# A change to a kernel

A Trainium2 kernel in raw Bass. Each change is traced through the code before it is run; then its result is given, and at the end why.

## The inputs

From the reference program:

~~~python
kernel_name = 'mk_flamingo_gated_d4_seqx_r8_492d82'
~~~

The reference program's inputs, by name, type and shape:

~~~text
x: float32 [4, 512, 128]
ctx_1024: float32 [4, 77, 128]
mask_BxS2_bk0: bool [4, 77]
mask_BxS2_ff1: float32 [4, 77]
mask_Bx1xSxS2_ik1: int32 [4, 1, 512, 77]
g_xattn: float32 [4]
g_ffn: float32 [4]
L0_xattn_ln_x_g: float32 [128]
L0_xattn_ln_x_b: float32 [128]
L0_xattn_ln_l_g: float32 [128]
L0_xattn_ln_l_b: float32 [128]
L0_xattn_q_gamma: float32 [64]
L0_xattn_k_gamma: float32 [64]
L0_xattn_W_q: float32 [128, 128]
L0_xattn_W_kv: float32 [128, 256]
L0_xattn_W_out: float32 [128, 128]
L0_xattn_b_out: float32 [128]
L0_ffn_Wg: float32 [128, 8]
L0_ffn_bg: float32 [8]
L0_ffn_W0: float32 [8, 128, 512]
L0_ffn_b0: float32 [8, 512]
L0_ffn_W1: float32 [8, 128, 512]
L0_ffn_b1: float32 [8, 512]
L0_ffn_W2: float32 [8, 512, 128]
L0_ffn_b2: float32 [8, 128]
L1_xattn_Wq: float32 [128, 128]
L1_xattn_bq: float32 [128]
L1_xattn_Wk: float32 [128, 128]
L1_xattn_bk: float32 [128]
L1_xattn_Wv: float32 [128, 128]
L1_xattn_bv: float32 [128]
L1_xattn_Wo: float32 [128, 128]
L1_xattn_bo: float32 [128]
L1_ffn_router_w: float32 [128, 8]
L1_ffn_router_b: float32 [8]
L1_ffn_w1: float32 [8, 128, 512]
L1_ffn_b1: float32 [8, 512]
L1_ffn_w2: float32 [8, 512, 128]
L1_ffn_b2: float32 [8, 128]
L2_xattn_Wq: float32 [128, 128]
L2_xattn_bq: float32 [128]
L2_xattn_Wk: float32 [128, 128]
L2_xattn_bk: float32 [128]
L2_xattn_Wv: float32 [128, 128]
L2_xattn_bv: float32 [128]
L2_xattn_Wp: float32 [128, 128]
L2_xattn_bp: float32 [128]
L2_ffn_W_fc: float32 [512, 128]
L2_ffn_ln_w: float32 [512]
L2_ffn_ln_b: float32 [512]
L2_ffn_W_proj: float32 [128, 512]
L3_xattn_Wq: float32 [128, 128]
L3_xattn_bq: float32 [128]
L3_xattn_Wk: float32 [128, 128]
L3_xattn_bk: float32 [128]
L3_xattn_Wv: float32 [128, 128]
L3_xattn_bv: float32 [128]
L3_xattn_Wo: float32 [128, 128]
L3_xattn_bo: float32 [128]
L3_ffn_w_gate: float32 [352, 128]
L3_ffn_w_up: float32 [352, 128]
L3_ffn_w_down: float32 [128, 352]
~~~

## The kernel

This version passes the check below. Parts that the changes do not touch are left out, as marked.

~~~python
from contextlib import ExitStack
import numpy as np
import concourse.bass as bass
from concourse import mybir
F32 = mybir.dt.float32
# ... lines 6 to 11 stand in the diff
B, S, D = 4, 512, 128
CTX = 77
P = 128
TB = S // P
NT = B * TB
T = B * S
H0, DH0 = 2, 64
H, DH = 16, 8
E, HID = 8, 512
HC = HID // P
I3 = 352
CAP = 256
# ... lines 24 to 28 left out
WIN = 3
FIRST_HEAD = [min(P * c // CTX, H - WIN) for c in range(RC)]
# ... lines 31 to 36 stand in the diff
COL = {}
for _name, _n in [("lnx_g", 1), ("lnx_b", 1), ("lnl_g", 1), ("lnl_b", 1), ("q_gamma", 1), ("k_gamma", 1),
# ... lines 39 to 43 left out
MAT = {n: i for i, n in enumerate(
    ["wq0", "wk0", "wv0", "wo0", "wq1", "wk1", "wv1", "wo1", "wq2", "wk2", "wv2", "wo2", "wq3", "wk3", "wv3", "wo3",
# ... lines 46 to 57 stand in the diff
        def sem(name):
            return ctx.enter_context(nc.semaphore(name))
        ps = ctx.enter_context(nc.psum_tensor("ps", [P, 8, 512], F32))
        x = sb("x", [P, NT, D])
        cols = sb("cols", [P, NCOL])
        rows = sb("rows", [P, NROW])
# ... lines 64 to 69 left out
        wa = sb("wa", [P, E, HID])
        wb = sb("wb", [P, E, HID])
# ... lines 72 to 78 stand in the diff
        vc0 = sb("vc0", [CTX, B, D])
        kT = sb("kT", [P, 3, B, CTX])
# ... lines 81 to 91 left out
        tg = sb("tg", [P, 8])
# ... lines 93 to 98 left out
        xn = sb("xn", [P, TB, D])
        xnT = sb("xnT", [P, S])
        xnT1 = sb("xnT1", [P, B, S])
# ... lines 102 to 116 left out
        gact = sb("gact", [P, 2, S])
        hg = sb("hg", [P, 2, S])
# ... lines 119 to 130 stand in the diff
        rT = wc[:, 0:5, :, :].rearrange("p a b c -> p (a b c)").rearrange("p (t c q) -> p t c q", t=2, c=RC)
        qT = sb("qT", [P, S])
# ... lines 133 to 148 left out
        def col(name, j=0, p=P):
            a = COL[name][0] + j
            return cols[0:p, a:a + 1]
# ... lines 152 to 154 left out
        def mat(name):
            return mats[:, MAT[name], :]
        ident = mat("ident")
        def bank(k, n=512, p=P):
            return ps[0:p, k, 0:n]
        ld_x = [sem(f"ld_x{b}") for b in range(B)]
        ld_ctx, ld_small, ld_mats = sem("ld_ctx"), sem("ld_small"), sem("ld_mats")
# ... lines 162 to 166 left out
        xn_ready, xT_ready, xnT_ready = sem("xn_ready"), sem("xT_ready"), sem("xnT_ready")
        pre_pe, pre_dve, pre_act, pre_pool = sem("pre_pe"), sem("pre_dve"), sem("pre_act"), sem("pre_pool")
        pre_var, pre_rstd = sem("pre_var"), sem("pre_rstd")
        kbd_ready = sem("kbd_ready")
        out_ready = sem("out_ready")
        a0 = {n: sem("a0_" + n) for n in ["qkv", "qkvc", "ss", "rs", "qkn", "qkT", "qkTc", "s", "mx", "p", "pT",
                                          "pTv", "pTa", "pv", "on", "oT", "oTc", "y"]}
        moe = [{n: sem(f"moe{m}_" + n) for n in ["lg", "top", "e", "cb", "cT", "cTc", "b2", "h", "g", "hg",
# ... lines 175 to 180 stand in the diff
        f3 = {n: sem("f3_" + n) for n in ["h", "t", "u", "q", "T", "Tc", "yt"]}
        block = ctx.enter_context(nc.Block())
        def wait(eng, s, value):
            if isinstance(value, int) and value <= 0:
                return
            eng.wait_ge(s, value)
# ... lines 187 to 206 left out
        def after(s, b, last):
            return (s, b + 1) if not last else (s + 1, 0)
# ... lines 209 to 211 left out
        def _(sp):
# ... lines 213 to 220 left out
            sp.dma_start(e1w1[:, :, :], e1_w1_in).then_inc(ld_moe1, 16)
            sp.dma_start(e1w2[:, :, :, :], e1_w2_in).then_inc(ld_moe1, 16)
            sp.dma_start(raw[:, 0:HID], fc_in).then_inc(ld_late, 16)
            sp.dma_start(raw[:, HID:2 * HID].rearrange("p (c d) -> p c d", c=HC), proj_in).then_inc(ld_late, 16)
            sp.dma_start(raw[:, 2 * HID:2 * HID + 6 * D].rearrange("p (t n) -> p t n", t=2), gu_in)\
# ... lines 226 to 231 stand in the diff
        @block.gpsimd
        def _(pool):
            steps = Steps(pool, pool_step)
            def power(n, ready, done, count, at=0):
                wait(pool, ready, count)
                pool.tensor_tensor(rstd[:, at:at + n], ve[:, at:at + n], mhalf[:, at:at + n], ALU.pow)\
                    .then_inc(done, 1)
            def build_kbd(l, b):
                pool.tensor_tensor(kbd_h[:, bass.ds(b * H, H), :],
                                   kT[:, l - 1, b, :].unsqueeze(1).to_broadcast([P, H, CTX]),
                                   hmask[:, :].unsqueeze(2).to_broadcast([P, H, CTX]), ALU.mult)\
                    .then_inc(kbd_ready, 1)
# ... lines 244 to 249 stand in the diff
            for b in range(B):
# ... lines 251 to 293 left out
            plain(1)
# ... lines 295 to 300 stand in the diff
                power(1, f2["v"], f2["r"], b * TB + (i + 1), at=8 + i)
# ... lines 302 to 314 left out
        def _(pe):
            def transpose_xn(s, b):
                pe.wait_ge(xn_ready, b + (s * B + 1))
                k = b + s * B
                if not (isinstance(k, int) and k == 0):
                    pe.wait_ge(xnT_ready, k)
                for i in range(TB):
                    ins = pe.transpose(ps[:, 7, i * P:(i + 1) * P], xn[:, i, :], ident)
                ins.then_inc(xT_ready, 1)
            def over(main):
                over_batches(pe, None, main)
# ... lines 326 to 443 left out
            def logits(m, b):
                for i in range(TB):
                    ins = pe.matmul(ps[:, 6, i * E:(i + 1) * E], xnT[:, i * P:(i + 1) * P], wr[:, m * E:(m + 1) * E],
                                    start=True, stop=True)
                ins.then_inc(moe[m]["lg"], 1)
            def experts(m, b, last):
                a = moe[m]
                nu = E * HC
                w_up, w_dn, src = (wa, wc, xnT) if m == 0 else (e1w1, e1w2, None)
                rhs = xnT[:, :] if m == 0 else xnT1[:, bass.ds(b, 1), :].rearrange("p a s -> p (a s)")
                def up(u):
                    e, c = u // HC, u % HC
                    if u >= 2:
                        pe.wait_ge(a["hg"], b * nu + (u - 1))
                    ins = pe.matmul(bank(u % 2), w_up[:, e, c * P:(c + 1) * P], rhs, start=True, stop=True)
                    if m == 0:
                        ins = pe.matmul(bank(2 + u % 2), wb[:, e, c * P:(c + 1) * P], rhs, start=True, stop=True)
                    ins.then_inc(a["h"], 1)
                def bias_rows():
                    pe.wait_ge(a["cb"], b + 1)
                    src_w = comb
                    for i in range(TB):
                        ins = pe.transpose(ps[0:E, 6, i * P:(i + 1) * P], comb[:, i, :], ident)
# ... lines 467 to 473 stand in the diff
                if m == 1:
                    pe.wait_ge(a["cb"], b + 1)
                for u in range(nu):
                    e, c = u // HC, u % HC
                    if u + 1 < nu:
                        up(u + 1)
                    if u == 3:
                        bias_rows()
                    if m == 0 and last:
                        late_weights(u)
                    if u == nu - 2 and m == 0:
                        transpose_xn(*after(1, b, last))
                    if u == nu - 2 and m == 1 and last:
                        transpose_xn(4, 0)
                    pe.wait_ge(a["hg"], b * nu + (u + 1))
                    if c == 0 and e >= 2:
                        pe.wait_ge(a["acc"], b * E + (e - 1))
                    for i in range(TB):
                        ins = pe.matmul(ps[:, 4 + e % 2, i * P:(i + 1) * P], hg[:, u % 2, i * P:(i + 1) * P],
                                        w_dn[:, e, c, :], start=(c == 0 and i == 0), stop=(c == HC - 1),
                                        skip_group_check=True)
                    ins.then_inc(a["y"], 1)
            def late_weights(u):
                if u == 7:
                    pe.wait_ge(lw_dve, 1)
                    pe.matmul(ps[:, 7, 0:2], mat("ones"), small[:, 0, 0:2], start=True, stop=True).then_inc(lw_pe, 1)
# ... lines 500 to 518 left out
                    pe.wait_ge(lw_act, 2)
            def moe0(b, last):
                pe.wait_ge(xnT_ready, b + (B + 1))
                logits(0, b)
                experts(0, b, last)
            pe.wait_ge(ld_moe0, 48)
            over(moe0)
            def attention(s, l):
                a = att[l]
                def queries(b):
                    pe.wait_ge(xnT_ready, b + (s * B + 1))
                    pe.matmul(bank(7), mat(f"wq{l}"), xnT[:, :], start=True, stop=True).then_inc(a["q"], 1)
# ... lines 531 to 585 left out
            def route1(b, last):
                pe.wait_ge(xnT_ready, b + (3 * B + 1))
                logits(1, b)
                if not last:
# ... lines 590 to 611 stand in the diff
                    pe.wait_ge(xnT_ready, b + (5 * B + 1))
                wait(pe, f2["g"], b * TB + (i - 1))
# ... lines 614 to 670 left out
        def _(act):
            act.dma_start(rows[:, :], rows_in).then_inc(ld_small, 16)
            act.dma_start(cols[:, :], cols_in).then_inc(ld_small, 16)
            act.dma_start(hmask[:, :], hmask_in).then_inc(ld_small, 16)
            act.dma_start(vmask[:, :, :], vmask_in).then_inc(ld_small, 16)
# ... lines 676 to 687 stand in the diff
                else:
                    act.activation(xnT[:, :], bank(7), ACT.Copy).then_inc(xnT_ready, 1)
            def over(main):
                over_batches(act, None, main)
            act.wait_ge(ld_small, 9 * 16)
# ... lines 693 to 712 left out
            for h in range(H0):
                ins = act.activation(kc0[:, h, :, :].rearrange("p b k -> p (b k)"), bank(0, B * CTX), ACT.Copy,
                                     scale=kgam[:, 1 + h:2 + h])
# ... lines 716 to 751 left out
            def copy_oT(b, a):
                act.wait_ge(a["oT"], b + 1)
                act.activation(oT[:, :], bank(4), ACT.Copy).then_inc(a["oTc"], 1)
            copy_xT(0, 0)
            for i in range(TB):
                copy_qkv(0, i, i)
            over(att0)
            def copy_combT(m, b):
                act.wait_ge(moe[m]["cT"], b + 1)
                act.activation(combT[:, :], ps[0:E, 6, :], ACT.Copy).then_inc(moe[m]["cTc"], 1)
            def late_weights(u):
                if u == 22:
                    act.wait_ge(lw_pe, 3)
                    for t in range(2):
                        ins = act.activation(guT[:, t, :], ps[:, 6 + t, 0:I3], ACT.Copy)
# ... lines 767 to 772 left out
            def moe0(b, last):
                a = moe[0]
                act.wait_ge(a["top"], b + 1)
                act.activation(small[:, 4, 0:TB], small[:, 3, 0:TB], ACT.Exp).then_inc(a["e"], 1)
                for u in range(E * HC):
                    if u == 3:
                        copy_combT(0, b)
                    if last:
                        late_weights(u)
                    act.wait_ge(a["h"], b * E * HC + (u + 1))
                    if u >= 2:
                        act.wait_ge(a["hg"], b * E * HC + (u - 1))
# ... lines 785 to 788 left out
            def attention(s, l):
                a = att[l]
                scale = DH ** -0.5 if l == 3 else 1.0
# ... lines 792 to 821 left out
            def route1(b, last):
                if not last:
                    copy_xT(3, b + 1)
# ... lines 825 to 842 stand in the diff
                wait(act, f2["T"], b * TB + (i - 1))
                act.activation(gact[:, i % 2, :], bank(i % 2), ACT.Gelu).then_inc(f2["g"], 1)
            def ffn2(b, last):
                for i in range(TB):
                    act.wait_ge(f2["T"], b * TB + (i + 1))
# ... lines 848 to 883 left out
        def _(dve):
# ... lines 885 to 912 left out
            def ln_a(s, b):
                stats(lambda i: tile(b, i), TB).then_inc(ln_var, 1)
            def ln_b(s, b):
# ... lines 916 to 921 stand in the diff
                    steps(ins)
                    stats(lambda i: xn[:, i, :], TB).then_inc(ln0_var, 1)
                    return
                if s == 7:
                    steps(ins)
                    f = xn[:, :, :].rearrange("p a d -> p (a d)")
                    n = TB * D // BLK
                    ins = quantise(f, f, n, qz[:, :], qe[:, :], small[:, 5, 0:n], small[:, 6, 0:n], small[:, 7, 0:n])
                ins.then_inc(xn_ready, 1)
# ... lines 931 to 935 left out
            def over(main):
                over_batches(V, steps, main)
            def residual(b, y, gate, l):
                steps(V.scalar_tensor_tensor(out=xb(b), in0=y.rearrange("p (i d) -> p i d", i=TB), scalar=gate,
                                             in1=xb(b), op0=ALU.mult, op1=ALU.add))
                if l is not None:
                    steps(V.tensor_tensor(xb(b), xb(b), resc[:, l:l + 1, :].to_broadcast([P, TB, D]), ALU.add))
# ... lines 943 to 949 left out
                ins = V.tensor_scalar(acc[:, l - 1, :], mat("ones"), col(f"bv{l}"), None, ALU.mult)
# ... lines 951 to 1058 left out
            ln_b(0, 0)
            ln_c(0)
            lengths(0)
            scale_qk(0)
            over(att0)
            def combine(m, b, last, w):
                a = moe[m]
                nu = E * HC
                def gather(e):
                    V.wait_ge(a["y"], b * nu + (e * HC + HC))
                    for i in range(TB):
                        ins = V.scalar_tensor_tensor(out=acc[:, i, :], in0=ps[:, 4 + e % 2, i * P:(i + 1) * P],
                                                     scalar=w(i, e), in1=acc[:, i, :], op0=ALU.mult, op1=ALU.add)
                    steps(ins)
                    V.sem_inc(a["acc"], 1)
                def start():
                    V.wait_ge(a["b2"], b + 1)
                    steps(V.tensor_copy(acc[:, :, :].rearrange("p i d -> p (i d)"), bank(6)))
                for u in range(nu):
                    e, c = u // HC, u % HC
                    if u == 4:
                        start()
                    if u == 12 and (m == 0 or last):
                        ln_a(*(after(1, b, last) if m == 0 else (4, 0)))
                    if u == 14 and (m == 0 or last):
                        ln_b(*(after(1, b, last) if m == 0 else (4, 0)))
                    if m == 0 and last:
                        late_weights(u)
                    if m == 0:
                        V.wait_ge(a["g"], b * nu + (u + 1))
                        if u >= 2:
                            V.wait_ge(a["y"], b * nu + (u - 1))
                        V.scalar_tensor_tensor(out=hg[:, u % 2, :], in0=bank(u % 2), scalar=col("b0", u),
                                               in1=gact[:, u % 2, :], op0=ALU.add, op1=ALU.mult).then_inc(a["hg"], 1)
                    if c == 1 and e >= 1:
                        gather(e - 1)
                gather(E - 1)
                residual(b, acc[:, :, :].rearrange("p i d -> p (i d)"), tg[:, 4 + m:5 + m], None)
            def logits(m, b):
                V.wait_ge(moe[m]["lg"], b + 1)
                r = row("bg" if m == 0 else "br")
                steps(V.tensor_tensor(small[:, 1, 0:TB * E].rearrange("p (i e) -> p i e", e=E),
# ... lines 1101 to 1103 left out
            def moe0(b, last):
# ... lines 1105 to 1118 left out
                iota = row("iota").unsqueeze(1).to_broadcast([P, TB, E])
                ix = small[:, 5, 0:2 * TB].rearrange("p (i k) -> p i k", k=2)
# ... lines 1121 to 1125 left out
                    ins = V.tensor_tensor(t[k], t[k], small[:, 7 + k, 0:TB].unsqueeze(2).to_broadcast([P, TB, E]),
                                          ALU.mult)
                steps(ins)
# ... lines 1129 to 1134 stand in the diff
                    V.wait_ge(ld_late, 64)
                    V.tensor_reduce(small[:, 0, 0:2], w, AX.X, ALU.add, apply_absolute_value=True).then_inc(lw_dve, 1)
# ... lines 1137 to 1149 left out
                        ins = V.tensor_scalar(osb[:, c, :], mat("ones"), col("ln_b", c), None, ALU.mult)
# ... lines 1151 to 1164 left out
            def attention(s, l):
# ... lines 1166 to 1183 left out
                                V.sem_inc(a["sb"], 1)
# ... lines 1185 to 1224 left out
                V.sem_inc(a["x"], 1)
# ... lines 1226 to 1228 left out
            def route1(b, last):
# ... lines 1230 to 1241 stand in the diff
                steps(V.reciprocal(small[:, 6, 0:TB], small[:, 5, 0:TB]))
                steps(V.tensor_tensor(sc1[:, bass.ds(b * TB, TB), :], ex,
# ... lines 1244 to 1286 stand in the diff
                steps(V.bn_stats(st2[:, i, :], gact[:, i % 2, :]))
                steps(V.bn_aggr(mv2[:, i, :], st2[:, i, :]))
                V.tensor_scalar(ve[:, 8 + i:9 + i], mv2[:, i, 1:2], LN_EPS, None, ALU.add).then_inc(f2["v"], 1)
# ... lines 1290 to 1332 left out
def constants():
    ident = np.eye(P, dtype=np.float32)
    ones = np.ones((P, P), np.float32)
    lower = np.triu(np.ones((P, P), np.float32), 1)
# ... lines 1337 to 1342 left out
def lay_out(a):
    ident, ones, lower, hmask, vmask = constants()
    n = {k: np.asarray(v) for k, v in a.items()}
    c = {
        "lnx_g": n["L0_xattn_ln_x_g"], "lnx_b": n["L0_xattn_ln_x_b"], "lnl_g": n["L0_xattn_ln_l_g"],
        "lnl_b": n["L0_xattn_ln_l_b"], "q_gamma": np.tile(n["L0_xattn_q_gamma"], H0),
        "k_gamma": np.tile(n["L0_xattn_k_gamma"], H0), "ln_w": n["L2_ffn_ln_w"], "ln_b": n["L2_ffn_ln_b"],
# ... lines 1350 to 1361 left out
        m[f"w{k}3"] = n[f"L3_xattn_W{k}"]
# ... lines 1363 to 1369 stand in the diff
    gu = np.stack([np.pad(n[f"L3_ffn_w_{k}"], pad).reshape(3, P, D).transpose(1, 0, 2).reshape(P, 3 * D)
                   for k in ("gate", "up")], 1)
    return {
        "x": n["x"].reshape(B, TB, P, D).transpose(0, 2, 1, 3),
        "ctx": n["ctx_1024"].transpose(1, 0, 2),
        "mask0": np.tile(n["mask_BxS2_bk0"].reshape(1, -1), (P, 1)),
        "mask3": n["mask_Bx1xSxS2_ik1"].reshape(B, TB, P, CTX).transpose(2, 0, 1, 3).reshape(P, NT, CTX),
        "cols": cols, "rows": rows, "mats": mats, "hmask": hmask, "vmask": vmask,
        "wr": np.concatenate([n["L0_ffn_Wg"], n["L1_ffn_router_w"]], 1),
# ... lines 1379 to 1384 stand in the diff
def kernel(**inputs):
# ... lines 1386 to 1388 left out
    arrays = {f"{k}_dram": np.ascontiguousarray(v) for k, v in lay_out(inputs).items()}
# ... lines 1390 to 1395 stand in the diff
~~~

## The check

Each version is built for the chip and then run in the instruction-level simulator with its race detector on. The run must end, and the outputs must be finite and agree with the reference within bounds. A version can fail by a data race, a semaphore race, a deadlock, NaN or inf, wrong values, a read of memory that it has not written, or a refusal by the build. The simulator fills memory that was never written with NaN and refuses most reads of bytes that still belong to an earlier tile.

## Change 1, to the kernel above

~~~diff
--- before.py
+++ after.py
@@ -6,6 +6,7 @@
 U32 = mybir.dt.uint32
 I32 = mybir.dt.int32
 U8 = mybir.dt.uint8
+BF16 = mybir.dt.bfloat16
 ALU = mybir.AluOpType
 ACT = mybir.ActivationFunctionType
 AX = mybir.AxisListType
@@ -31,6 +32,8 @@
 CHUNK_ROWS = [min(P, ROWS - P * c) for c in range(RC)]
 NEG = -3.4028234663852886e38
 BITS = 30
+SLOT_TILES = CAP // P
+NV = 5
 VW = WIN * (DH + 1)
 BLK = 16
 C3 = [(0, 128), (128, 128), (256, 96)]
@@ -46,12 +49,12 @@
      "ident", "ones", "lower"])}
 ROW = {}
 for _name, _n in [("bo0", D), ("bo1", D), ("bo2", D), ("bo3", D), ("g", 8), ("bg", E), ("br", E), ("iota", E),
-                  ("mask1", B * CTX)]:
+                  ("mask1", B * CTX), ("slots", CAP)]:
     ROW[_name] = (max([a + n for a, n in ROW.values()], default=0), _n)
 NROW = max(a + n for a, n in ROW.values())
 def flamingo_kernel(nc, x_in, ctx_in, mask0_in, mask3_in, cols_in, rows_in, mats_in, hmask_in, vmask_in, wr_in,
                     e0_w0_in, e0_w1_in, e0_w2_in, e0_b2_in, e1_w1_in, e1_w2_in, e1_b2_in,
-                    fc_in, proj_in, gu_in, down_in, out):
+                    ids_in, fc_in, proj_in, gu_in, down_in, xn_rows, y_rows, out):
     with ExitStack() as ctx:
         def sb(name, shape, dt=F32):
             return ctx.enter_context(nc.sbuf_tensor(name, shape, dt))
@@ -72,7 +75,7 @@
         wc = sb("wc", [P, E, HC, D])
         e1w1 = sb("e1w1", [P, E, HID])
         e1w2 = sb("e1w2", [P, E, HC, D])
-        b2s = sb("b2s", [E, 2, D])
+        b2s = sb("b2s", [E, D])
         ctxs = sb("ctxs", [CTX, B, D])
         ctxT = sb("ctxT", [P, B, CTX])
         kc0 = sb("kc0", [P, H0, B, CTX])
@@ -119,12 +122,29 @@
         small = sb("small", [P, 12, 32])
         eqs = sb("eqs", [P, NT * E])
         gts = sb("gts", [P, NT * E])
-        thr = sb("thr", [P, 4, E], U32)
+        thr = sb("thr", [P, 10, E], U32)
         idx8 = sb("idx8", [P, TB, 8], U32)
         top8 = sb("top8", [P, TB, 8])
         comb = sb("comb", [P, TB, E])
         combT = sb("combT", [E, S])
         acc = sb("acc", [P, TB, D])
+        xg = xnT1[:, :, :].rearrange("p b (i d) -> p (b i) d", i=TB)
+        wa_f = wa[:, :, :].rearrange("p e n -> p (e n)")
+        onehot = wb[:, :, :].rearrange("p e n -> p (e n)").bitcast(BF16)\
+            .rearrange("p (t j n) -> p t j n", t=2, j=NT)
+        y_slots = wa_f[:, 0:E * CAP].rearrange("p (n d) -> p n d", d=D)
+        xgT = wa_f[:, E * CAP:E * CAP + 2 * CAP].rearrange("p (t n) -> p t n", t=2)
+        b2_row = wa_f[0:1, E * CAP + 2 * CAP:E * CAP + 2 * CAP + E * D]
+        hid = wc[:, 0:4, :, :].rearrange("p a b c -> p (a b c)").rearrange("p (t c n) -> p t c n", t=2, c=HC)
+        y_load = wc[:, 4:8, :, :].rearrange("p a b c -> p (a b) c")
+        reach = wa_f[:, 0:3 * NT * E].rearrange("p (k e t) -> p k e t", k=3, e=E)
+        ids = sb("ids", [P, NT, 2])
+        spare = wa_f[:, E * CAP + 2 * CAP + E * D:]
+        slot = spare[:, 0:NT * E].rearrange("p (t e) -> p t e", e=E)
+        known = spare[:, NT * E:NT * E + NT * E * NV // 2].bitcast(BF16).rearrange("p (t e v) -> p t e v", e=E, v=NV)
+        iota_s = sb("iota_s", [P, CAP], BF16)
+        slot_row = sb("slot_row", [P, E, SLOT_TILES], U32)
+        slot_w = sb("slot_w", [P, E, SLOT_TILES])
         sc1 = sb("sc1", [P, NT, E])
         wsel = sb("wsel", [P, NT, E])
         sc_sb = wb[:, 0:6, :].rearrange("p a b -> p (a b)")[:, 0:2 * ROWS].rearrange("p (t r) -> p t r", t=2)
@@ -175,6 +195,10 @@
                                                  "y", "acc"]} for m in range(2)]
         att = [None] + [{n: sem(f"att{l}_" + n) for n in ["q", "qc", "s", "sb", "mx", "sub", "t", "p", "pv", "on",
                                                           "oT", "oTc", "y", "x"]} for l in (1, 2, 3)]
+        x1 = {n: sem("x1_" + n) for n in ["rows", "zero", "b2", "oh", "iv", "ix", "T", "Tc", "h", "hr", "y", "ys",
+                                          "added"]}
+        x1_got = [sem(f"x1_got{k}") for k in range(2)]
+        ld_y = [sem(f"ld_y{b}") for b in range(B)]
         tk_cnt, tk_tot, tk_eq, tk_rank, tk_done = (sem("tk_" + n) for n in ["cnt", "tot", "eq", "rank", "done"])
         lw_dve, lw_pe, lw_act = sem("lw_dve"), sem("lw_pe"), sem("lw_act")
         f2 = {n: sem("f2_" + n) for n in ["h", "g", "v", "r", "n", "T", "Tc", "yt"]}
@@ -226,6 +250,16 @@
                 .then_inc(ld_late, 16)
             sp.dma_start(oT[:, 0:I3], down_in).then_inc(ld_late, 16)
             for b in range(B):
+                sp.wait_ge(xn_ready, 3 * B + b + 1)
+                sp.dma_start(xn_rows[b * S:(b + 1) * S, :].rearrange("(i p) d -> p i d", p=P), xn[:, :, :])\
+                    .then_inc(x1["rows"], 16)
+                if b == 0:
+                    sp.dma_start(b2_row, e1_b2_in.rearrange("(a e) d -> a (e d)", a=1)).then_inc(x1["b2"], 16)
+            sp.wait_ge(x1["added"], E * SLOT_TILES * 16)
+            for b in range(B):
+                sp.dma_start(y_load[:, b * TB:(b + 1) * TB, :],
+                             y_rows[b * S:(b + 1) * S, :].rearrange("(i p) d -> p i d", p=P)).then_inc(ld_y[b], 16)
+            for b in range(B):
                 sp.wait_ge(out_ready, b + 1)
                 sp.dma_start(out[b], x[:, TB * b:TB * b + TB, :]).then_inc(stored, 16)
             sp.wait_ge(stored, 16 * B)
@@ -244,6 +278,9 @@
             def ln(s, b):
                 power(TB, ln_var, ln_rstd, s * B + b + 1)
             steps(pool.memset(mhalf[:, :], -0.5))
+            steps(pool.memset(hg[:, 0, 0:D], 0.0))
+            pool.dma_start(y_rows.rearrange("(t p) d -> p t d", p=P), hg[:, 0:1, 0:D].to_broadcast([P, NT, D]))\
+                .then_inc(x1["zero"], 16)
             pool.memset(ve[:, :], 1.0).then_inc(pre_pool, 1)
             pool.memset(kbd[:, B * ROWS:], 0.0)
             pool.wait_ge(pre_act, 2)
@@ -295,6 +332,26 @@
             attention(2, 1)
             with pool.Fori(0, B - 1) as b:
                 ln(3, b + 1)
+            pool.wait_ge(x1["rows"], B * 16)
+            pool.wait_ge(x1["zero"], 16)
+            def fetch(e):
+                pool.wait_ge(x1["ix"], e + 1)
+                wait(pool, x1["T"], e - 1)
+                for j in range(SLOT_TILES):
+                    at = bass.IndirectOffsetOnAxis(ap=slot_row[:, e, j:j + 1], axis=0)
+                    pool.indirect_dma_start(xg[:, e * SLOT_TILES + j, :], None, xn_rows[:, :], at)\
+                        .then_inc(x1_got[e % 2], 16)
+            fetch(0)
+            fetch(1)
+            for e in range(E):
+                if e + 2 < E:
+                    fetch(e + 2)
+                pool.wait_ge(x1["ys"], e + 1)
+                wait(pool, x1["added"], e * SLOT_TILES * 16)
+                for j in range(SLOT_TILES):
+                    at = bass.IndirectOffsetOnAxis(ap=slot_row[:, e, j:j + 1], axis=0)
+                    pool.indirect_dma_start(y_rows[:, :], at, y_slots[:, e * SLOT_TILES + j, :], None,
+                                            compute_op=ALU.add).then_inc(x1["added"], 16)
             ln(4, 0)
             attention(4, 2)
             def hidden(b, i):
@@ -467,7 +524,7 @@
                     ins.then_inc(a["cT"], 1)
                     pe.wait_ge(a["cTc"], b + 1)
                     for i in range(TB):
-                        ins = pe.matmul(ps[:, 6, i * P:(i + 1) * P], combT[:, i * P:(i + 1) * P], b2s[:, m, :],
+                        ins = pe.matmul(ps[:, 6, i * P:(i + 1) * P], combT[:, i * P:(i + 1) * P], b2s[:, :],
                                         start=True, stop=True)
                     ins.then_inc(a["b2"], 1)
                 up(0)
@@ -590,22 +647,65 @@
                     transpose_xn(3, b + 1)
                 pe.wait_ge(moe[1]["top"], b + 1)
             over(route1)
-            with pe.Fori(0, BITS) as k:
+            with pe.Fori(0, BITS // 2) as k:
                 pe.wait_ge(tk_cnt, k + 1)
-                pe.matmul(ps[:, 0, 0:E], mat("ones"), small[:, 2, 0:E], start=True, stop=True).then_inc(tk_tot, 1)
+                pe.matmul(ps[:, 0, 0:3 * E], mat("ones"), small[:, 2, 0:3 * E], start=True, stop=True)\
+                    .then_inc(tk_tot, 1)
             pe.wait_ge(tk_eq, 1)
             pe.matmul(ps[:, 0, 0:E], mat("ones"), small[:, 2, 0:E], start=True, stop=True).then_inc(tk_tot, 1)
-            pe.matmul(ps[:, 1, 0:NT * E], mat("lower"), eqs[:, 0:NT * E], start=True, stop=False,
-                      skip_group_check=True)
-            for k in range(1, NT):
-                ins = pe.matmul(ps[:, 1, k * E:NT * E], mat("ones"), eqs[:, 0:(NT - k) * E], start=False,
-                                stop=(k == NT - 1), skip_group_check=True)
-            ins.then_inc(tk_rank, 1)
+            def ranks(k, chosen):
+                pe.matmul(ps[:, k, 0:NT * E], mat("lower"), chosen(0, NT * E), start=True, stop=False,
+                          skip_group_check=True)
+                for t in range(1, NT):
+                    ins = pe.matmul(ps[:, k, t * E:NT * E], mat("ones"), chosen(0, (NT - t) * E), start=False,
+                                    stop=(t == NT - 1), skip_group_check=True)
+                ins.then_inc(tk_rank, 1)
+            ranks(1, lambda a, b: eqs[:, a:b])
+            pe.wait_ge(tk_done, 1)
+            ranks(2, lambda a, b: eqs[:, a:b])
+            def by_slot(e):
+                pe.wait_ge(x1["oh"], e + 1)
+                for j in range(SLOT_TILES):
+                    for t in range(NT):
+                        ins = pe.matmul(ps[:, 6, j * NV:(j + 1) * NV], onehot[:, e % 2, t, j * P:(j + 1) * P],
+                                        known[:, t, e, :], start=(t == 0), stop=(t == NT - 1))
+                ins.then_inc(x1["iv"], 1)
+            def up1(e):
+                pe.wait_ge(x1["Tc"], e + 1)
+                wait(pe, x1["hr"], e - 1)
+                for c in range(HC):
+                    ins = pe.matmul(ps[:, 2 * (e % 2) + c // 2, c % 2 * CAP:(c % 2 + 1) * CAP],
+                                    e1w1[:, e, c * P:(c + 1) * P], xgT[:, e % 2, :], start=True, stop=True)
+                ins.then_inc(x1["h"], 1)
+            def down1(e):
+                pe.wait_ge(x1["hr"], e + 1)
+                wait(pe, x1["ys"], e - 1)
+                for j in range(SLOT_TILES):
+                    o = ps[:, 4 + e % 2, j * D:(j + 1) * D]
+                    pe.matmul(o, mat("ones")[0:1, :], b2_row[:, e * D:(e + 1) * D], start=True, stop=False)
+                    for c in range(HC):
+                        ins = pe.matmul(o, hid[:, e % 2, c, j * P:(j + 1) * P], e1w2[:, e, c, :], start=False,
+                                        stop=(c == HC - 1))
+                ins.then_inc(x1["y"], 1)
+            by_slot(0)
+            pe.wait_ge(x1["ix"], 1)
+            by_slot(1)
             pe.wait_ge(ld_moe1, 32)
-            pe.wait_ge(tk_done, 1)
-            def moe1(b, last):
-                experts(1, b, last)
-            over(moe1)
+            pe.wait_ge(x1["b2"], 16)
+            for e in range(E):
+                if e + 2 < E:
+                    pe.wait_ge(x1["ix"], e + 2)
+                    by_slot(e + 2)
+                pe.wait_ge(x1_got[e % 2], (e // 2 + 1) * SLOT_TILES * 16)
+                wait(pe, x1["Tc"], e)
+                for j in range(SLOT_TILES):
+                    ins = pe.transpose(ps[:, 7, j * P:(j + 1) * P], xg[:, e * SLOT_TILES + j, :], ident)
+                ins.then_inc(x1["T"], 1)
+                if e >= 1:
+                    down1(e - 1)
+                up1(e)
+            down1(E - 1)
+            transpose_xn(4, 0)
             attention(4, 2)
             def up2(b, i):
                 if i == 0:
@@ -676,12 +776,10 @@
             act.dma_start(mask0[:, :], mask0_in).then_inc(ld_small, 16)
             act.dma_start(mask3[:, :, :], mask3_in).then_inc(ld_small, 16)
             act.dma_start(wr[:, :], wr_in).then_inc(ld_small, 16)
-            act.dma_start(b2s[:, 0, :], e0_b2_in).then_inc(ld_small, 16)
-            act.dma_start(b2s[:, 1, :], e1_b2_in).then_inc(ld_small, 16)
+            act.dma_start(b2s[:, :], e0_b2_in).then_inc(ld_small, 16)
+            act.dma_start(ids[:, :, :], ids_in).then_inc(ld_small, 16)
             def copy_xT(s, b):
                 act.wait_ge(xT_ready, b + (s * B + 1))
-                if s == 3:
-                    act.activation(xnT1[:, bass.ds(b, 1), :].rearrange("p a s -> p (a s)"), bank(7), ACT.Copy)
                 if s == 0:
                     act.activation(xnT[:, :], bank(7), ACT.Identity, bias=col("lnl_b"), scale=col("lnl_g"))\
                         .then_inc(xnT_ready, 1)
@@ -825,18 +923,18 @@
                 act.wait_ge(moe[1]["top"], b + 1)
                 act.activation(small[:, 4, 0:TB * E], small[:, 3, 0:TB * E], ACT.Exp).then_inc(moe[1]["e"], 1)
             over(route1)
-            def moe1(b, last):
-                a = moe[1]
-                for u in range(E * HC):
-                    if u == 3:
-                        copy_combT(1, b)
-                    act.wait_ge(a["h"], b * E * HC + (u + 1))
-                    if u >= 2:
-                        act.wait_ge(a["y"], b * E * HC + (u - 1))
-                    act.activation(hg[:, u % 2, :], bank(u % 2), ACT.Relu, bias=col("c1", u)).then_inc(a["hg"], 1)
-                if last:
-                    copy_xT(4, 0)
-            over(moe1)
+            for e in range(E):
+                act.wait_ge(x1["T"], e + 1)
+                wait(act, x1["h"], e - 1)
+                act.activation(xgT[:, e % 2, :], bank(7, CAP), ACT.Copy).then_inc(x1["Tc"], 1)
+                act.wait_ge(x1["h"], e + 1)
+                wait(act, x1["y"], e - 1)
+                for c in range(HC):
+                    ins = act.activation(hid[:, e % 2, c, :],
+                                         ps[:, 2 * (e % 2) + c // 2, c % 2 * CAP:(c % 2 + 1) * CAP], ACT.Relu,
+                                         bias=col("c1", e * HC + c))
+                ins.then_inc(x1["hr"], 1)
+            copy_xT(4, 0)
             attention(4, 2)
             def gelu(b, i):
                 act.wait_ge(f2["h"], b * TB + (i + 1))
@@ -916,6 +1014,8 @@
                 k = b + s * B
                 V.wait_ge(ln_rstd, k + 1)
                 wait(V, xT_ready, k)
+                if s == 3:
+                    wait(V, x1["rows"], b * 16)
                 for i in range(TB):
                     ins = center(xn[:, i, :], tile(b, i), i)
                 if s == 0:
@@ -1129,6 +1229,7 @@
                 V.tensor_tensor(comb[:, :, :], t[0], t[1], ALU.add).then_inc(a["cb"], 1)
                 V.wait_ge(a["cb"], b + 1)
                 combine(0, b, last, lambda i, e: comb[:, i, e:e + 1])
+            V.wait_ge(x1["zero"], 16)
             def late_weights(u):
                 w = raw[:, 0:2 * HID].rearrange("p (t n) -> p t n", t=2)
                 if u == 6:
@@ -1230,12 +1331,13 @@
                 a = moe[1]
                 if not last:
                     ln_a(3, b + 1)
-                    ln_b(3, b + 1)
                 lg = logits(1, b)
                 steps(V.tensor_reduce(small[:, 2, 0:TB], lg, AX.X, ALU.max))
                 V.tensor_tensor(small[:, 3, 0:TB * E].rearrange("p (i e) -> p i e", e=E), lg,
                                 small[:, 2, 0:TB].unsqueeze(2).to_broadcast([P, TB, E]), ALU.subtract)\
                     .then_inc(a["top"], 1)
+                if not last:
+                    ln_b(3, b + 1)
                 V.wait_ge(a["e"], b + 1)
                 ex = small[:, 4, 0:TB * E].rearrange("p (i e) -> p i e", e=E)
                 steps(V.tensor_reduce(small[:, 5, 0:TB], ex, AX.X, ALU.add))
@@ -1244,43 +1346,90 @@
                                       small[:, 6, 0:TB].unsqueeze(2).to_broadcast([P, TB, E]), ALU.mult))
             over(route1)
             sc_e = sc1[:, :, :].rearrange("p t e -> p e t")
-            reach = eqs[:, 0:NT * E].rearrange("p (e t) -> p e t", e=E)
-            V.memset(thr[:, 0, 0:E], 0)
-            steps(V.memset(thr[:, 1, 0:E], 1 << (BITS - 1)))
+            best, bits, tries, enough = thr[:, 0:1, :], thr[:, 1:4, :], thr[:, 4:7, :], thr[:, 7:10, :]
+            V.memset(best, 0)
+            for n in range(3):
+                ins = V.memset(bits[:, n, :], (n + 1) << (BITS - 2))
+            steps(ins)
             steps.restart()
-            with V.Fori(0, BITS) as k:
+            with V.Fori(0, BITS // 2) as k:
                 steps.restart()
-                steps(V.tensor_tensor(thr[:, 2, 0:E], thr[:, 0, 0:E], thr[:, 1, 0:E], ALU.bitwise_or))
-                steps(V.tensor_tensor(reach, sc_e, thr[:, 2, 0:E].bitcast(F32).unsqueeze(2).to_broadcast([P, E, NT]),
+                steps(V.tensor_tensor(tries, best.to_broadcast([P, 3, E]), bits, ALU.bitwise_or))
+                for n in range(3):
+                    ins = V.tensor_tensor(reach[:, n, :, :], sc_e,
+                                          tries[:, n, :].bitcast(F32).unsqueeze(2).to_broadcast([P, E, NT]),
+                                          ALU.is_ge)
+                steps(ins)
+                V.tensor_reduce(small[:, 2, 0:3 * E].rearrange("p (k e) -> p k e", e=E), reach, AX.X, ALU.add)\
+                    .then_inc(tk_cnt, 1)
+                steps(V.tensor_scalar(bits, bits, 2, None, ALU.logical_shift_right))
+                V.wait_ge(tk_tot, k + 1)
+                steps(V.tensor_scalar(enough, bank(0, 3 * E).rearrange("p (k e) -> p k e", e=E), float(CAP), None,
                                       ALU.is_ge))
-                V.tensor_reduce(small[:, 2, 0:E], reach, AX.X, ALU.add).then_inc(tk_cnt, 1)
-                steps(V.tensor_scalar(thr[:, 1, 0:E], thr[:, 1, 0:E], 1, None, ALU.logical_shift_right))
-                V.wait_ge(tk_tot, k + 1)
-                steps(V.tensor_scalar(thr[:, 3, 0:E], bank(0, E), float(CAP), None, ALU.is_ge))
-                steps(V.copy_predicated(thr[:, 0, 0:E], thr[:, 3, 0:E], thr[:, 2, 0:E]))
+                for n in range(3):
+                    steps(V.copy_predicated(best[:, 0, :], enough[:, n, :], tries[:, n, :]))
             steps.restart()
             above = gts[:, :].rearrange("p (t e) -> p t e", e=E)
             equal = eqs[:, :].rearrange("p (t e) -> p t e", e=E)
-            cut = thr[:, 0, 0:E].bitcast(F32).unsqueeze(1).to_broadcast([P, NT, E])
+            cut = best[:, 0, :].bitcast(F32).unsqueeze(1).to_broadcast([P, NT, E])
             V.tensor_tensor(above, sc1[:, :, :], cut, ALU.is_gt)
             steps(V.tensor_tensor(equal, sc1[:, :, :], cut, ALU.is_equal))
             V.tensor_reduce(small[:, 2, 0:E], gts[:, :].rearrange("p (t e) -> p e t", e=E), AX.X, ALU.add)\
                 .then_inc(tk_eq, 1)
-            V.wait_ge(tk_tot, BITS + 1)
+            V.tensor_copy(iota_s[:, :], rows[:, ROW["slots"][0]:ROW["slots"][0] + CAP])
+            V.tensor_copy(known[:, :, :, 0:2], ids[:, :, :].unsqueeze(2).to_broadcast([P, NT, E, 2]))
+            steps(V.tensor_copy(known[:, :, :, 2], sc1[:, :, :]))
+            steps(V.tensor_tensor(slot[:, :, :], sc1[:, :, :], known[:, :, :, 2], ALU.subtract))
+            steps(V.tensor_copy(known[:, :, :, 3], slot[:, :, :]))
+            steps(V.tensor_tensor(known[:, :, :, 4], slot[:, :, :], known[:, :, :, 3], ALU.subtract))
+            V.wait_ge(tk_tot, BITS // 2 + 1)
             steps(V.tensor_scalar(small[:, 3, 0:E], bank(0, E), -1.0, float(CAP), ALU.mult, ALU.add))
             V.wait_ge(tk_rank, 1)
-            rank = wsel[:, :, :]
-            steps(V.tensor_tensor(rank, bank(1, NT * E).rearrange("p (t e) -> p t e", e=E),
+            chosen = wsel[:, :, :]
+            steps(V.tensor_tensor(chosen, bank(1, NT * E).rearrange("p (t e) -> p t e", e=E),
                                   small[:, 3, 0:E].unsqueeze(1).to_broadcast([P, NT, E]), ALU.is_lt))
-            steps(V.tensor_tensor(rank, rank, equal, ALU.mult))
-            steps(V.tensor_tensor(rank, rank, above, ALU.add))
-            steps(V.tensor_tensor(rank, rank, sc1[:, :, :], ALU.mult))
-            V.sem_inc(tk_done, 1)
-            def moe1(b, last):
-                V.tensor_copy(comb[:, :, :], wsel[:, bass.ds(b * TB, TB), :]).then_inc(moe[1]["cb"], 1)
-                V.wait_ge(moe[1]["cb"], b + 1)
-                combine(1, b, last, lambda i, e: comb[:, i, e:e + 1])
-            over(moe1)
+            steps(V.tensor_tensor(chosen, chosen, equal, ALU.mult))
+            V.tensor_tensor(equal, chosen, above, ALU.add).then_inc(tk_done, 1)
+            V.wait_ge(tk_done, 1)
+            steps(V.tensor_scalar(slot[:, :, :], equal, -float(2 * T), float(2 * T), ALU.mult, ALU.add))
+            V.wait_ge(tk_rank, 2)
+            steps(V.tensor_tensor(slot[:, :, :], slot[:, :, :], bank(2, NT * E).rearrange("p (t e) -> p t e", e=E),
+                                  ALU.add))
+            def onehots(e):
+                wait(V, x1["iv"], e - 1)
+                for t in range(NT):
+                    ins = V.tensor_scalar(onehot[:, e % 2, t, :], iota_s[:, :], slot[:, t, e:e + 1], None,
+                                          ALU.is_equal)
+                ins.then_inc(x1["oh"], 1)
+            def scale(e):
+                V.wait_ge(x1["y"], e + 1)
+                for j in range(SLOT_TILES):
+                    ins = V.tensor_scalar(y_slots[:, e * SLOT_TILES + j, :], ps[:, 4 + e % 2, j * D:(j + 1) * D],
+                                          slot_w[:, e, j:j + 1], None, ALU.mult)
+                ins.then_inc(x1["ys"], 1)
+            onehots(0)
+            onehots(1)
+            for e in range(E):
+                V.wait_ge(x1["iv"], e + 1)
+                v = ps[:, 6, 0:SLOT_TILES * NV].rearrange("p (j v) -> p j v", v=NV)
+                steps(V.tensor_copy(small[:, 4, 0:SLOT_TILES * NV].rearrange("p (j v) -> p j v", v=NV), v))
+                v = small[:, 4, 0:SLOT_TILES * NV].rearrange("p (j v) -> p j v", v=NV)
+                steps(V.scalar_tensor_tensor(out=small[:, 5, 0:SLOT_TILES], in0=v[:, :, 0], scalar=float(P),
+                                             in1=v[:, :, 1], op0=ALU.mult, op1=ALU.add))
+                V.tensor_reduce(slot_w[:, e, :], v[:, :, 2:NV], AX.X, ALU.add)
+                steps(V.tensor_copy(slot_row[:, e, :], small[:, 5, 0:SLOT_TILES]))
+                V.sem_inc(x1["ix"], 1)
+                if e + 2 < E:
+                    onehots(e + 2)
+                if e >= 1:
+                    scale(e - 1)
+            scale(E - 1)
+            for b in range(B):
+                V.wait_ge(ld_y[b], 16)
+                residual(b, y_load[:, b * TB:(b + 1) * TB, :].rearrange("p i d -> p (i d)"), tg[:, 5:6], None)
+                if b == 0:
+                    ln_a(4, 0)
+                    ln_b(4, 0)
             attention(4, 2)
             def hidden(b, i):
                 V.wait_ge(f2["g"], b * TB + (i + 1))
@@ -1363,7 +1512,8 @@
     mats = np.stack([m[k] for k in MAT], 1)
     r = {"bo0": n["L0_xattn_b_out"], "bo1": n["L1_xattn_bo"], "bo2": n["L2_xattn_bp"], "bo3": n["L3_xattn_bo"],
          "g": np.concatenate([n["g_xattn"], n["g_ffn"]]), "bg": n["L0_ffn_bg"], "br": n["L1_ffn_router_b"],
-         "iota": np.arange(E, dtype=np.float32), "mask1": n["mask_BxS2_ff1"].reshape(-1)}
+         "iota": np.arange(E, dtype=np.float32), "mask1": n["mask_BxS2_ff1"].reshape(-1),
+         "slots": np.arange(CAP, dtype=np.float32)}
     rows = np.tile(np.concatenate([r[k] for k in ROW])[None, :], (P, 1))
     by_chunk = lambda w: w.reshape(E, HC, P, D).transpose(2, 0, 1, 3)
     pad = ((0, 3 * P - I3), (0, 0))
@@ -1379,6 +1529,7 @@
         "e0_w0": n["L0_ffn_W0"].transpose(1, 0, 2), "e0_w1": n["L0_ffn_W1"].transpose(1, 0, 2),
         "e0_w2": by_chunk(n["L0_ffn_W2"]), "e0_b2": n["L0_ffn_b2"],
         "e1_w1": n["L1_ffn_w1"].transpose(1, 0, 2), "e1_w2": by_chunk(n["L1_ffn_w2"]), "e1_b2": n["L1_ffn_b2"],
+        "ids": np.stack(np.broadcast_arrays(np.arange(NT)[None, :], np.arange(P)[:, None]), 2).astype(np.float32),
         "fc": n["L2_ffn_W_fc"].T, "proj": n["L2_ffn_W_proj"].T.reshape(HC, P, D).transpose(1, 0, 2),
         "gu": gu, "down": n["L3_ffn_w_down"],
     }
@@ -1390,6 +1541,7 @@
     args = [nc.dram_tensor(k, v.shape, mybir.dt.from_np(v.dtype), kind="ExternalInput").ap()
             for k, v in arrays.items()]
     out = nc.dram_tensor("out_dram", (B, P, TB, D), F32, kind="ExternalOutput").ap()
-    flamingo_kernel(nc, *args, out)
+    scratch = [nc.dram_tensor(k, (T, D), F32).ap() for k in ("xn_rows", "y_rows")]
+    flamingo_kernel(nc, *args, *scratch, out)
     result = run_bass_kernel_spmd(nc, [arrays], core_ids=[0]).results[0]["out_dram"]
     return result.reshape(B, P, TB, D).transpose(0, 2, 1, 3).reshape(B, S, D)
~~~

### Trace

1. Inventory, in diff order.
 - BF16, SLOT_TILES=2 and NV=5 are added. Row "slots" (256) is appended. `b2s` becomes [E, D].
 - `thr` grows to 10 rows. New views cover `wa`, `wb`, `wc` and `xnT1`. New tensors are `ids`, `iota_s`, `slot_row`, `slot_w`. The dict `x1`, `x1_got` and `ld_y` add 13+2+4 semaphores.
 - SP stores `xn` to `xn_rows`, loads `b2_row`, and later loads `y_load`.
 - Pool zeroes `y_rows` through `hg`, then gathers rows per expert and scatter-adds results.
 - PE: 15 threshold rounds, two rank passes (banks 1 and 2), then `by_slot` (bank 6), `up1` (banks 0-3), `down1` (banks 4-5), transposes (bank 7).
 - ACT: copies `xgT`, applies Relu into `hid`. `copy_xT` no longer writes `xnT1`.
 - DVE: waits on `rows` and `zero`, reorders `ln_b` in `route1`, does a two-bit search, one-hots, `scale`, residuals.
 - Host: layouts and two DRAM scratch tensors.

2. View sizes. `wa` has 8*512 = 4096 words per partition. `y_slots` takes 0:2048, `xgT` 2048:2560, `b2_row` 2560:3584 on partition 0, and `spare` 3584:4096. `slot` needs 128 words and `known` 320, so 448 of 512. `onehot` needs 2*16*256 = 8192 bf16, exactly the 4096 words of `wb`. `hid` takes 2*4*256 = 2048 words, exactly `wc[:, 0:4]`; `y_load` takes the other 16 tiles. `reach` takes 384 words of the region that `y_slots` uses later. All views fit.

3. Does zeroing through `hg` collide with moe0? Pool's `steps(pool.memset(hg[:, 0, 0:D], 0.0))` precedes the DMA that increments `x1["zero"]`. DVE issues `V.wait_ge(x1["zero"], 16)` after the definition of moe0, ahead of the call that writes `hg`, since only definitions are printed nearby. That closes it as far as the lines show.

4. Is `xn` overwritten while SP stores it? SP for batch b waits `xn_ready` ≥ 12+b+1. DVE in `ln_b` with s=3 waits `x1["rows"]` ≥ 16b. At b=1 it needs 16, which only the batch 0 store can supply, because the batch 1 store waits for the later `xn_ready`. For b=3 it needs 48. Stage 4 comes after Pool's wait for 64, through `added` and `ld_y`. Ordered.

5. Threshold search. `bits` starts at 1,2,3 times 2^28 and shifts by 2, so 15 rounds cover bits 29 to 0. `tries` rises with n, so the three sequential `copy_predicated` leave the largest accepted trial. PE writes 24 columns of bank 0 and increments `tk_tot`; DVE waits k+1, and the last wait is 16 = 15 + 1. `small[:, 2]` is rewritten only after the matmul that read it has incremented `tk_tot`. The counts agree.

6. Ranks. The first pass writes bank 1 from `eqs`; DVE waits `tk_rank` ≥ 1 before it rewrites `equal`. PE waits `tk_done` ≥ 1 and writes bank 2, and DVE waits `tk_rank` ≥ 2. A chosen token gets slot 0..255, an unchosen one at least 4096. Integers to 255 are exact in bf16, and the score is split into three bf16 parts, so the row number 128t+p and the weight can be recovered.

7. Now the four-engine expert loop, by hand. How far does each queue get?
 DVE: `onehots(0)` and `onehots(1)` give `oh`=2. At e=0 it waits `iv` ≥ 1, increments `ix` to 1, and runs `onehots(2)` after `iv` ≥ 1, giving `oh`=3. At e=1 it waits `iv` ≥ 2, increments `ix` to 2, runs `onehots(3)` (`iv` ≥ 2), giving `oh`=4. Then `if e >= 1: scale(e - 1)` runs `scale(0)`, whose first line is `V.wait_ge(x1["y"], e + 1)`, so `y` ≥ 1.
 PE: `by_slot(0)` gives `iv`=1, then `ix` ≥ 1, `by_slot(1)` gives `iv`=2. At e=0 it waits `pe.wait_ge(x1["ix"], e + 2)`, value 2, which arrives; `by_slot(2)` needs `oh` ≥ 3, present, and gives `iv`=3. Then `x1_got[0]` ≥ 32 from Pool's `fetch(0)`, transposes, `T`=1, and `up1(0)` after `Tc` ≥ 1, giving `h`=1.
 At e=1 PE first executes `pe.wait_ge(x1["ix"], e + 2)`, value 3.

8. Who can bring `ix` to 3? The sole increment is DVE's `V.sem_inc(x1["ix"], 1)`, and the third one is in its e=2 trip, after `scale(0)` in trip e=1. `scale(0)` needs `y` ≥ 1. The sole increment of `y` is in `down1`, and `down1(0)` is issued by PE at `if e >= 1: down1(e - 1)` in trip e=1, below the wait for `ix` ≥ 3. Could PE pass its wait and run `down1(0)` early? The Trainium skill gives TensorE only a pull-ahead of weight loads with matmuls in program order, and the wait stands ahead of these on the same stream; it likewise gives the vector queue strict FIFO order. So PE waits on DVE's trip 2, and DVE in trip 1 waits on PE's `down1(0)`.

9. Can another engine break the cycle? ACT finishes expert 0: `h` ≥ 1, Relu, `hr`=1, then waits `T` ≥ 2, which PE would give later in e=1. Pool runs `fetch(0)` and `fetch(1)`, then `fetch(2)` in trip 0 stops at `ix` ≥ 3. SP waits for `added`. None increments `ix` or `y`. Every semaphore involved increases by fixed amounts from program text, so no timing escapes this.

10. Remaining places, briefly. `x1_got` parity: `fetch(e)` waits `T` ≥ e-1, so the increments of e and e+2 cannot mix. Bank 6 is rewritten only after `ix` shows that the earlier copy finished. `up1` waits `hr` and `down1` waits `ys` at distance two, matching bank parity. Scatter-adds are chained by `added` ≥ 32e, with rows unique inside one expert. K=1 bias matmul uses partition 0 for both operands. No illegal operand appears in the printed lines, and per-partition growth is about 1.5 KiB, against a total that cannot be formed.

11. Weighing. The slot views, search, ranks and handoffs hold in the printed lines. The cycle of step 8 is met on the second PE expert trip on every schedule, before any output is stored. The forecast is a hang: PE at `ix` ≥ 3, DVE at `y` ≥ 1.

Verdict before the run: it deadlocks (chance of passing: 3 in 100).

### Result

The version deadlocked.

~~~text
DeadlockException: Deadlock detected!
simulate(): machine quiescent with 16 timeline(s) still parked — deadlock:
  core 0 I-2457: parked on SemWait { wait: SyncWait { sync_type: semaphore, id: 218, ant_name: Some("x1_ix"), wait_mode: sem_ge_imm, wait_value: Some(3), wait_reg: None }, receive_overhead_ns: 12 }
  core 0 I-279: parked on SemWait { wait: SyncWait { sync_type: semaphore, id: 218, ant_name: Some("x1_ix"), wait_mode: sem_ge_imm, wait_value: Some(3), wait_reg: None }, receive_overhead_ns: 8 }
  core 0 I-4696: parked on SemWait { wait: SyncWait { sync_type: semaphore, id: 219, ant_name: Some("x1_T"), wait_mode: sem_ge_imm, wait_value: Some(2), wait_reg: None }, receive_overhead_ns: 8 }
  core 0 I-6676: parked on SemWait { wait: SyncWait { sync_type: semaphore, id: 223, ant_name: Some("x1_y"), wait_mode: sem_ge_imm, wait_value: Some(1), wait_reg: None }, receive_overhead_ns: 7 }
[cut]
~~~

## Trying a fix

Step 8 found it. The two timelines parked on `x1_ix` at 3 are PE's wait at e=1 and Pool's `fetch(2)`; `x1_y` at 1 is DVE in `scale(0)`, `x1_T` at 2 is ACT. The message is cut. PE must issue `down1(e - 1)` ahead of its wait for `ix` ≥ e+2.

~~~diff
--- before.py
+++ after.py
@@ -694,7 +694,4 @@
             pe.wait_ge(x1["b2"], 16)
             for e in range(E):
-                if e + 2 < E:
-                    pe.wait_ge(x1["ix"], e + 2)
-                    by_slot(e + 2)
                 pe.wait_ge(x1_got[e % 2], (e // 2 + 1) * SLOT_TILES * 16)
                 wait(pe, x1["Tc"], e)
@@ -705,4 +702,7 @@
                     down1(e - 1)
                 up1(e)
+                if e + 2 < E:
+                    pe.wait_ge(x1["ix"], e + 2)
+                    by_slot(e + 2)
             down1(E - 1)
             transpose_xn(4, 0)
~~~

In trip e PE now gives `y` = e before it waits for `ix` ≥ e+2, so `scale(e - 1)` can finish and DVE reaches its next increment. `by_slot(e + 2)` still precedes the DVE trip that needs it, and bank 6 keeps its guard. Pool's `fetch(e + 2)` needs only `ix` ≥ e+3 and `T` ≥ e+1, both reachable. No count changes. The risk is a fault the hang hid, such as two scatter-adds in flight on `y_rows`. Chance of passing: 77 in 100.

The patched version passed the check.

The pass confirms that moving `by_slot(e + 2)` below `down1(e - 1)` cures the deadlock; the patched version was not run on a chip. "PE must issue" is too strong: DVE running `scale` one trip later would also break the cycle. The move keeps all of the change but gives up issuing `by_slot(e + 2)` ahead of the gather wait, and it now also stands behind the `Tc` and `hr` waits of `up1(e)`.

## Why change 1 failed

The rule comes from the code: a wait must not precede, on its own stream, the work that its incrementer needs. Before the change, `up(u + 1)` in `experts` waited for `hg` ≥ b * nu + u, which asked only for matmuls that PE had already issued. A chip would hang too, since the Trainium skill keeps matmuls in program order and VectorE FIFO; not run there.

The trace in hindsight. The forecast was right. Steps 8 and 9 decided it and hold. Step 3 rests on left-out lines, since the DVE call of moe0 is not printed and "only definitions are printed nearby" is an inference. The patched version leaves that wait, the `wa` and `wb` views, the ranks and the scatter-add chain as the change wrote them, so its pass shows that they satisfy the check together; it tests none of them alone.

To carry over. When a software-pipelined loop places a prefetch wait ahead of the consumer step on one engine, run both engines past the trips that the prologue covers and check that the awaited increment does not itself need that later step.
